# Two-layer graph network: windowed edge attention, then mean edge messages

A Trainium2 kernel in raw Bass, and a series of changes to it. Each change is traced through the code, then its result is given.

The kernel cuts 50000 nodes into 500 tiles of 100, works on batches of ten tiles, and treats each batch as five pairs with a 128-edge window per tile. `steps` issues the first three batches unrolled, loops two batches per `Fori` round, and unrolls the tail; the tensor, scalar and vector engines each run their own `step0` or `step1` and look ahead or behind through `k.plus`. The tensor engine transposes, projects and aggregates into PSUM, the scalar engine applies relu and exp and copies PSUM to SBUF, and the vector engine does index work, statistics, scores and running maxima. Buffers carry a batch or pair parity, and named semaphores such as `L0.idx`, `L0.dv`, `L0.tile` and `L0.mid`, counted per batch by `count`, order the hand-overs. Tiles with more edges than a window, or an unsorted edge list, go through a separate chunked path.

## The inputs

The reference program's inputs, by name, type and shape:

~~~text
x: float32 [50000, 128]
src: int32 [50000]
dst: int32 [50000]
edge_attr_64: float32 [50000, 64]
L0_gnn_Wq: float32 [128, 128]
L0_gnn_bq: float32 [128]
L0_gnn_Wk: float32 [128, 128]
L0_gnn_bk: float32 [128]
L0_gnn_Wv: float32 [128, 128]
L0_gnn_bv: float32 [128]
L0_gnn_Wskip: float32 [128, 128]
L0_gnn_bskip: float32 [128]
L1_gnn_W_kernel: float32 [128, 256]
L1_gnn_W_bias: float32 [256]
L1_gnn_We_kernel: float32 [64, 128]
L1_gnn_We_bias: float32 [128]
~~~

## The kernel

This version passes the check below. Parts that the changes do not touch are left out, as marked.

~~~python
from contextlib import ExitStack
import numpy as np
import concourse.bass as bass
from concourse import mybir
from concourse.alu_op_type import AluOpType as ALU
F32 = mybir.dt.float32
BF16 = mybir.dt.bfloat16
I32 = mybir.dt.int32
ACT = mybir.ActivationFunctionType
AX_X = mybir.AxisListType.X
N, D, E, HEADS, DE = 50000, 128, 50000, 4, 64
CH = D // HEADS
NODES = 100
TILES = N // NODES
WIN = 128
B = 10
BATCHES = TILES // B
PAIRS = B // 2
BH = B * HEADS
FIRST = PAIRS - 1
EPS = 1e-5
BIG = 3.0e38
SCALE = 1.0 / float(np.sqrt(CH))
ROWS = 125
EROWS = E // ROWS
TG = TILES // ROWS
RSQRT_BITS = float(0x5F3759DF)
NEWTON = 3
N_IDX, N_SEG, N_STAT, N_TILE, N_MID, N_FIN = 4, 3, 4 + 3 * NEWTON, 3 * PAIRS, 4, 4 * PAIRS
N_OUT = 3 * PAIRS
STAT_STEPS = N_STAT + 1
T_DVE = (STAT_STEPS + 8, STAT_STEPS + 6)
T_ACT = (3, 2)
T_PE = (2, 2)
C_DVE = (STAT_STEPS + 16, STAT_STEPS + 4)
C_ACT = (4, 2)
C_PE = (5, 2)
NEVER = 2.0 * TILES
class Batch:
    def __init__(self, off, i=None):
        self.off, self.i = off, i
    def plus(self, n):
        return Batch(self.off + n, self.i)
    @property
    def par(self):
        return self.off % 2
    @property
    def known(self):
        return self.i is None
    def count(self, per, n):
        return self.off * per + n if self.known else self.i * (2 * per) + (self.off * per + n)
    def half(self, per, n):
        return (self.off // 2) * per + n if self.known else self.i * per + ((self.off // 2) * per + n)
def wait(eng, sem, value):
    if isinstance(value, int) and value <= 0:
        return
    eng.wait_ge(sem, value)
def pairs_ahead(k, j):
    return k.plus(j // PAIRS), j % PAIRS
def exists(k):
    return not k.known or 0 <= k.off < BATCHES
def steps(eng, body, first, last):
    inner = first + 3
    rounds = (last - 4 - inner) // 2
    for n in range(first, inner):
        body(Batch(n))
    with eng.Fori(0, rounds) as i:
        for n in (inner, inner + 1):
            body(Batch(n, i))
    for n in range(inner + 2 * rounds, last + 1):
        body(Batch(n))
def build(nc, x, edges, ea, Wq, bq, Wk, bk, Wv, bv, Ws, bs, W1, b1, We, be, out):
    x1 = nc.dram_tensor("x1_rows", (N, D), F32, kind="Internal").ap()
    starts_dram = nc.dram_tensor("window_starts", (2 * TG, ROWS), I32, kind="Internal").ap()
    with ExitStack() as ctx:
        def sb(name, shape, dt=F32):
            return ctx.enter_context(nc.sbuf_tensor("sb_" + name, shape, dt))
        def bank(name):
            return ctx.enter_context(nc.psum_tensor("ps_" + name, [128, 512], F32))
        def sem(name):
            return ctx.enter_context(nc.semaphore(name))
        ident = sb("ident", [128, 128])
        iota = sb("iota", [128, NODES])
        n0tab = sb("n0tab", [B, BATCHES])
        rep = sb("rep", [B, BH])
        ones = sb("ones", [128, 128])
        ones_b = sb("ones_b", [128, 128], BF16)
        w0 = sb("w0", [128, 4, D])
# ... lines 89 to 204 left out
                def s(name):
                    return sem(f"L{n}_{name}")
# ... lines 207 to 239 left out
                def s(name):
                    return sem(f"L{n}_long_{name}")
# ... lines 242 to 324 left out
            def features(k):
                p = k.par
                wait(sp, L1.agg, k.plus(-2).count(B, B))
                sp.wait_ge(starts_in, 16)
                for t in range(B):
                    start = sp.value_load(starts[0:1, bass.ds(k.count(B, t), 1)], min_val=0, max_val=E - WIN)
                    sp.dma_start(eaw[:, p, t, 0:DE], ea[bass.ds(start, WIN), :]).then_inc(L1.ea[p], 16)
            def nodes(L, k, table, part):
                p = k.par
                first, last = ((0, 2 * FIRST), (2 * FIRST, B))[part]
                wait(sp, L.tile, k.plus(-2).count(N_TILE, 3 * last // 2))
                rows = table[bass.ds(k.count(B * NODES, first * NODES), (last - first) * NODES), :]
                sp.dma_start(xn[:, p, first:last, :], rows.rearrange("(t n) d -> n t d", n=NODES)
                             ).then_inc(L.xn[part][p], 16)
            def store(L, k, table, done_sem, per):
                p = k.par
                sp.wait_ge(done_sem, k.count(per, per))
                rows = table[bass.ds(k.count(B * NODES, 0), B * NODES), :]
                sp.dma_start(rows.rearrange("(t n) d -> n t d", n=NODES), xo[:, p, :, :]).then_inc(L.stored[p], 16)
# ... lines 344 to 362 left out
            def long_rows(L, S, table):
                def before(i, tile, n):
                    sp.wait_ge(S.dve_tile, i * T_DVE[S.n])
                    sp.sem_inc(S.go, 1)
                    sp.dma_start(xn[:, 0, 0, :], table[bass.ds(tile * NODES, NODES), :]).then_inc(S.rows, 16)
                return before
            def long_edges(S):
                def chunk(c, tile, n):
                    sp.wait_ge(S.dve, n * C_DVE[S.n])
                    sp.sem_inc(S.go, 1)
                    sp.dma_start(chunk_e[:], edges[bass.ds(c * ROWS, ROWS), :]).then_inc(S.edges, 16)
                    if S is S1:
                        sp.dma_start(eaw[0:ROWS, 0, 0, 0:DE], ea[bass.ds(c * ROWS, ROWS), :]).then_inc(S.feat, 16)
                return chunk
            def long_store(S, to):
                def after(i, tile, n):
                    sp.wait_ge(S.dve_tile, i * T_DVE[S.n] + T_DVE[S.n])
                    sp.sem_inc(S.go, 1)
                    sp.dma_start(to[bass.ds(tile * NODES, NODES), :], xo[:, 0, 0, :]).then_inc(S.stored, 16)
                    sp.wait_ge(S.stored, i * 16)
                    sp.sem_inc(S.go, 1)
                return after
# ... lines 385 to 430 left out
            def long_gather(S, table):
                def chunk(c, tile, n):
                    pool.wait_ge(S.edges, n * 16)
                    pool.wait_ge(S.act, n * C_ACT[S.n])
                    pool.sem_inc(S.go, 1)
                    pool.indirect_dma_start(out=xs[0:ROWS, 0, 0, :], out_offset=None, in_=table,
                                            in_offset=bass.IndirectOffsetOnAxis(ap=chunk_e[:, 0:1], axis=0)
                                            ).then_inc(S.gathered, 16)
                return chunk
# ... lines 440 to 445 left out
        def _(dve):
            dve.memset(next_e[:], E).then_inc(list_step, 1)
            dve.memset(weaug[:], 0.0).then_inc(zeroed, 1)
            dve.memset(bsplit[:], 0.0).then_inc(zeroed, 1)
# ... lines 450 to 452 left out
            dve.memset(st[:], 0.0).then_inc(zeroed, 1)
            dve.memset(hT[:], 0.0).then_inc(zeroed, 1)
            dve.memset(alpha[:], 0.0).then_inc(zeroed, 1)
            dve.memset(segm[:, :, 0:WIN + 1:WIN], -BIG).then_inc(zeroed, 1)
            dve.memset(eaw[:], 0.0).then_inc(zeroed, 1)
            dve.wait_ge(zeroed, 10)
# ... lines 459 to 466 left out
            dve.wait_ge(search, 2)
            dve.tensor_reduce(cnt1[:], cmp1[:], AX_X, ALU.add).then_inc(search, 1)
            dve.wait_ge(search, 3)
            dve.tensor_scalar(row_f[:], cnt1[:], -1.0, 0.0, ALU.add, ALU.max)
            dve.tensor_scalar(row_i[:], cnt1[:], -1.0, 0.0, ALU.add, ALU.max).then_inc(search, 1)
            dve.wait_ge(rows_gather, 16 * TG)
            for g in range(TG):
                ins = dve.tensor_scalar(cmp2[:, g, :], row_e[:, g, 1::2], thr[:, g:g + 1], None, ALU.is_lt)
            ins.then_inc(search, 1)
            dve.wait_ge(search, 5)
            dve.tensor_reduce(cnt2[:], cmp2[:], AX_X, ALU.add).then_inc(search, 1)
            dve.wait_ge(search, 6)
            dve.scalar_tensor_tensor(lo_f[:], row_f[:], float(ROWS), cnt2[:], ALU.mult, ALU.add).then_inc(search, 1)
            dve.wait_ge(search, 7)
            dve.tensor_scalar(st_f[:, 0:TG], lo_f[:], float(E - WIN), None, ALU.min)
# ... lines 482 to 486 left out
            dve.tensor_tensor(falls[:, EROWS - 1:EROWS], next_e[:], all_e[:, 2 * EROWS - 1:2 * EROWS], ALU.is_lt
                              ).then_inc(list_step, 1)
            dve.wait_ge(list_step, 2)
            dve.tensor_reduce(falls_any[:], falls[:], AX_X, ALU.max).then_inc(list_step, 1)
            dve.memset(zeros[:], 0.0)
            dve.memset(starts[0:1, 2 * TILES:2 * TILES + 1], E)
            dve.wait_ge(const_load, 16 * 12)
            flat = brow[:].rearrange("o j n -> o (j n)")[:, 0:5 * D]
            dve.tensor_copy(bpart[:, 0, :], flat).then_inc(bias_step, 1)
            dve.wait_ge(bias_step, 1)
            dve.tensor_tensor(bres[:, 0, :], flat, bpart[:, 0, :], ALU.subtract).then_inc(bias_step, 1)
            dve.wait_ge(bias_step, 2)
            dve.tensor_copy(bpart[:, 1, :], bres[:, 0, :]).then_inc(bias_step, 1)
            dve.wait_ge(bias_step, 3)
            dve.tensor_tensor(bres[:, 1, :], bres[:, 0, :], bpart[:, 1, :], ALU.subtract).then_inc(bias_step, 1)
            dve.wait_ge(bias_step, 4)
            dve.tensor_copy(bpart[:, 2, :], bres[:, 1, :]).then_inc(bias_step, 1)
            dve.tensor_tensor(bmsg[:, 0:D], brow[:, 5, :], berow[:], ALU.add).then_inc(bias_step, 1)
            dve.memset(bmsg[:, D:D + 1], 1.0).then_inc(bias_step, 1)
            dve.tensor_copy(w1m[:, 0:D], w1[:, D:2 * D]).then_inc(bias_step, 1)
            def list_long_tiles():
                lo = starts[0:1, TILES:2 * TILES]
                hi = starts[0:1, TILES + 1:2 * TILES + 1]
                dve.wait_ge(starts_in, 16)
                dve.tensor_tensor(run_len, hi, starts[0:1, 0:TILES], ALU.subtract)
                dve.tensor_scalar(chunk_lo[:], lo, 1.0 / ROWS, -1.0, ALU.mult, ALU.add)
                dve.tensor_scalar(chunk_hi[:], hi, 1.0 / ROWS, 2.0, ALU.mult, ALU.add)
                dve.wait_ge(falls_summed, 1)
                dve.tensor_scalar(unsorted[:, 0:1], ps_mT[0:1, 0:1], 1.0, None, ALU.min).then_inc(list_step, 1)
                dve.wait_ge(list_step, 4)
                dve.tensor_scalar(unsorted[:, 1:2], unsorted[:, 0:1], -1.0, 1.0, ALU.mult, ALU.add)
                dve.tensor_scalar(unsorted[:, 2:3], unsorted[:, 0:1], float(EROWS), None, ALU.mult)
                dve.tensor_scalar(is_long, run_len, float(WIN), unsorted[:, 0:1], ALU.is_gt, ALU.max
                                  ).then_inc(list_step, 1)
                dve.wait_ge(list_step, 5)
                dve.tensor_scalar(first_chunk[:], chunk_lo[:], 0.0, unsorted[:, 1:2], ALU.max, ALU.mult)
                dve.tensor_scalar(end_chunk[:], chunk_hi[:], unsorted[:, 2:3], float(EROWS), ALU.max, ALU.min
                                  ).then_inc(list_step, 1)
                dve.tensor_reduce(long_count_f[:], is_long, AX_X, ALU.add).then_inc(list_step, 1)
                dve.tensor_scalar(later, is_long, -NEVER, NEVER, ALU.mult, ALU.add).then_inc(list_step, 1)
                dve.wait_ge(list_step, 8)
                dve.tensor_copy(long_count[:], long_count_f[:]).then_inc(list_step, 1)
                dve.tensor_tensor(later, later, tile_no[:], ALU.add).then_inc(list_step, 1)
                dve.wait_ge(list_step, 10)
                dve.tensor_tensor_scan(later_min[:, ::-1], zeros[:, ::-1], later[:, ::-1], 2 * NEVER,
                                       ALU.add, ALU.min).then_inc(list_step, 1)
                dve.wait_ge(list_step, 11)
                dve.tensor_scalar(next_long[:], later_min[:], float(TILES - 1), None, ALU.min).then_inc(list_step, 1)
            def idx_rows(k):
                p = k.par
                dve.wait_ge(L0.win[p], k.half(16 * B, 16 * B))
                wait(dve, L0.turned_idx, k.plus(-2).count(1, 1))
                wait(dve, L0.spread, k.plus(-2).count(1, 1))
                pairs = rows_i[:, p, :].rearrange("b (e two) -> b e two", two=2)
                dve.tensor_copy(rows_f[:, p, 0, :], pairs[:, :, 0]).then_inc(L0.idx, 1)
                dve.tensor_scalar(rows_f[:, p, 1, :], pairs[:, :, 1], n0tab[:, bass.ds(k.count(1, 0), 1)], None,
                                  ALU.subtract).then_inc(L0.idx, 1)
            def idx_cols(k):
                dve.wait_ge(L0.turned_idx, k.count(1, 1))
                cols = bass.ds(k.count(B, 0), B)
                dve.tensor_copy(src_all[:, cols], ps_misc[:, 0:B]).then_inc(L0.idx, 1)
                dve.tensor_copy(drel_all[:, cols], ps_misc[:, B:2 * B]).then_inc(L0.idx, 1)
            def gather_cols(L, k):
                dve.wait_ge(L0.idx, k.count(N_IDX, 3))
                wait(dve, L.gat[k.par], k.half(16 * B, 0))
                dve.tensor_scalar(src_idx[:, k.par, :], src_all[:, bass.ds(k.count(B, 0), B)], 0, None, ALU.add
                                  ).then_inc(L.cols, 1)
            def segment_mask(k):
                p = k.par
                dve.wait_ge(L0.spread, k.count(1, 1))
                wait(dve, L0.seg, k.plus(-1).count(N_SEG, N_SEG))
                dve.tensor_copy(drep[:], ps_misc[0:BH, 0:WIN]).then_inc(L0.seg, 1)
                dve.wait_ge(L0.seg, k.count(N_SEG, 1))
                dve.tensor_tensor(dne[:], drep[:, 1:WIN], drep[:, 0:WIN - 1], ALU.not_equal).then_inc(L0.seg, 1)
                dve.wait_ge(L0.seg, k.count(N_SEG, 2))
                dve.tensor_scalar(segm[:, p, 1:WIN], dne[:], -BIG, None, ALU.mult).then_inc(L0.seg, 1)
            def members(L, k, first, last, used):
                p, tiles = k.par, last - first
                dve.wait_ge(L0.idx, k.count(N_IDX, 4))
                wait(dve, L.agg, used)
                dve.tensor_tensor(member[:, p, first:last, :],
                                  drel_all[:, bass.ds(k.count(B, first), tiles)].unsqueeze(2)
                                  .to_broadcast([128, tiles, NODES]),
                                  iota[:].unsqueeze(1).to_broadcast([128, tiles, NODES]), ALU.is_equal
                                  ).then_inc(L.member, 1)
            def source_stats(L, k):
                p = k.par
                dve.wait_ge(L.gat[p], k.half(16 * B, 16 * B))
                wait(dve, L.stat, k.plus(-2).count(N_STAT, 1))
                for t in range(B):
                    ins = dve.bn_stats(st[:, p, B + t, :], xs[:, p, t, :])
                ins.then_inc(L.bn, 1)
# ... lines 579 to 621 left out
            def all_stats(L, k):
                source_stats(L, k)
                node_stats(L, k, 0)
                node_stats(L, k, 1)
                for n in range(N_STAT + 1):
                    stat_step(L, k, n)
            def segment_max(k):
                p = k.par
                dve.wait_ge(L0.aT, k.count(1, 1))
                wait(dve, L0.maxT, k.plus(-1).count(1, 1))
                dve.tensor_tensor_scan(fmax[:], segm[:, p, 0:WIN], ps_misc[0:BH, 0:WIN], -BIG, ALU.add, ALU.max
                                       ).then_inc(L0.mid, 1)
                dve.wait_ge(L0.mid, k.count(N_MID, 1))
                dve.tensor_tensor_scan(smax[:, ::-1], segm[:, p, 1:WIN + 1][:, ::-1], fmax[:, ::-1], -BIG,
                                       ALU.add, ALU.max).then_inc(L0.mid, 1)
            def below_max(k):
                p = k.par
                dve.wait_ge(L0.maxT, k.count(1, 1))
                wait(dve, L0.exp, k.plus(-1).count(1, 1))
                dve.tensor_tensor(dl[:], alpha[:, p, 0:BH], ps_misc[:, 0:BH], ALU.subtract).then_inc(L0.mid, 1)
            def weigh(k):
                p = k.par
                dve.wait_ge(L0.exp, k.count(1, 1))
                wait(dve, L0.agg, k.plus(-2).count(PAIRS, PAIRS))
                split = dict(h=HEADS)
                dve.tensor_tensor(vw[:, p, :, 0:D].rearrange("e t (h c) -> e t h c", **split),
                                  qkv[:, p, :, 2 * D:3 * D].rearrange("e t (h c) -> e t h c", **split),
                                  vw[:, p, :, D:D + HEADS].unsqueeze(3).to_broadcast([128, B, HEADS, CH]),
                                  ALU.mult).then_inc(L0.mid, 1)
            def pair_scores(k, j):
                p = k.par
                dve.wait_ge(L0.dv, k.count(PAIRS, j + 1))
                dve.wait_ge(L0.qkv_sb, k.count(B, 2 * j + 2))
                wait(dve, L0.tile, k.count(N_TILE, 3 * j))
                t2 = slice(2 * j, 2 * j + 2)
                dve.tensor_tensor(prod[:], ps_dv[:, 2 * D:4 * D].rearrange("e (t c) -> e t c", t=2),
                                  qkv[:, p, t2, D:2 * D], ALU.mult).then_inc(L0.tile, 1)
                if j == 0:
                    wait(dve, L0.fin, k.plus(-2).count(N_FIN, N_FIN))
                dve.tensor_tensor(xsk[:, p, t2, :], xn[:, p, t2, :],
                                  ps_dv[0:NODES, 0:2 * D].rearrange("e (t c) -> e t c", t=2), ALU.add
                                  ).then_inc(L0.tile, 1)
                dve.wait_ge(L0.tile, k.count(N_TILE, 3 * j + 1))
                if j == 0:
                    wait(dve, L0.mid, k.plus(-2).count(N_MID, 3))
                dve.tensor_reduce(alpha[:, p, 2 * HEADS * j:2 * HEADS * (j + 1)],
                                  prod[:].rearrange("e t (h c) -> e (t h) c", h=HEADS), AX_X, ALU.add
                                  ).then_inc(L0.tile, 1)
            def out_step(k, j, n):
# ... lines 671 to 673 left out
                if n == 0:
                    dve.wait_ge(L0.agg, k.count(PAIRS, j + 1))
                wait(dve, L0.fin, k.count(N_FIN, 4 * j + n))
                if n == 0:
# ... lines 678 to 690 left out
            def step0(k):
                this, prev, nxt, nxt2, nxt3 = (exists(k.plus(n)) for n in (0, -1, 1, 2, 3))
                def out_and_stats(j, first):
                    for n in range(4):
                        if prev:
                            out_step(k.plus(-1), j, n)
                        if nxt and first is not None and first + n <= N_STAT:
                            stat_step(L0, k.plus(1), first + n)
                if prev:
                    pair_scores(k.plus(-1), PAIRS - 1)
                if nxt:
                    node_stats(L0, k.plus(1), 0)
                if prev:
                    segment_max(k.plus(-1))
                if nxt:
                    node_stats(L0, k.plus(1), 1)
                    stat_step(L0, k.plus(1), 0)
                if this:
                    pair_scores(k, 0)
                if nxt:
                    for n in (1, 2, 3):
                        stat_step(L0, k.plus(1), n)
                if prev:
                    below_max(k.plus(-1))
                if nxt:
                    for n in (4, 5, 6, 7):
                        stat_step(L0, k.plus(1), n)
                if prev:
                    weigh(k.plus(-1))
                if nxt:
                    for n in (8, 9):
                        stat_step(L0, k.plus(1), n)
                if this:
                    pair_scores(k, 1)
                out_and_stats(0, 10)
                if nxt:
                    segment_mask(k.plus(1))
                if nxt3:
                    idx_rows(k.plus(3))
                if nxt3:
                    idx_cols(k.plus(3))
                    gather_cols(L0, k.plus(3))
                out_and_stats(1, None)
                if this:
                    pair_scores(k, 2)
                out_and_stats(2, None)
                if nxt:
                    members(L0, k.plus(1), 0, 6, k.plus(-1).count(PAIRS, 3))
                out_and_stats(3, None)
                if this:
                    pair_scores(k, 3)
                out_and_stats(4, None)
                if nxt:
                    members(L0, k.plus(1), 6, B, k.plus(-1).count(PAIRS, PAIRS))
                if nxt2:
                    source_stats(L0, k.plus(2))
            for n in range(2):
                idx_rows(Batch(n))
                idx_cols(Batch(n))
                gather_cols(L0, Batch(n))
            segment_mask(Batch(0))
            idx_rows(Batch(2))
            idx_cols(Batch(2))
            list_long_tiles()
            members(L0, Batch(0), 0, 6, 0)
            members(L0, Batch(0), 6, B, 0)
            all_stats(L0, Batch(0))
            gather_cols(L0, Batch(2))
            source_stats(L0, Batch(1))
            steps(dve, step0, 0, BATCHES)
            def sum_step(k, j, n):
                p, q = k.par, (k.par * PAIRS + j) % 2
                t2 = slice(2 * j, 2 * j + 2)
                a = ps_self[q][0:NODES, 0:2 * D].rearrange("n (t c) -> n t c", t=2)
                m = ps_msg[q][0:NODES, 0:2 * (D + 4)].rearrange("n (t c) -> n t c", t=2)
                if n == 0:
# ... lines 767 to 769 left out
                elif n == 1:
                    dve.tensor_scalar(deg[:], m[:, :, D:D + 1], 1.0, None, ALU.max).then_inc(L1.tile, 1)
                else:
                    dve.wait_ge(L1.tile, k.count(N_OUT, 3 * j + 2))
# ... lines 774 to 781 left out
                def sums(j, first):
                    for n in range(3):
                        sum_step(k, j, n)
                        if nxt and first is not None:
                            stat_step(L1, k.plus(1), first + n)
# ... lines 787 to 832 left out
            def long_source_stats(S, n, first):
                base = n * C_DVE[S.n] + first
                dve.wait_ge(S.gathered, n * 16)
                dve.bn_stats(st[0:ROWS, 0, 1, :], xs[0:ROWS, 0, 0, :]).then_inc(S.dve, 1)
                for m in range(STAT_STEPS):
                    dve.wait_ge(S.dve, base + (1 + m))
                    stat_math(m, 0, slice(1, 2)).then_inc(S.dve, 1)
            def long_chunk0(c, tile, n):
                S, base = S0, n * C_DVE[0] + (STAT_STEPS + 4)
                long_members(S, tile, n)
                dve.wait_ge(S.dve, n * C_DVE[0] + 2)
                dve.tensor_scalar(outside[:], member[0:ROWS, 0, 0, :], -1.0, BIG, ALU.add, ALU.mult).then_inc(S.dve, 1)
                long_source_stats(S, n, 3)
                dve.wait_ge(S.act, n * C_ACT[0] + 3)
# ... lines 847 to 849 left out
                dve.tensor_reduce(alpha[0:ROWS, 0, 0:HEADS], prod[0:ROWS, 0, :].rearrange("e (h c) -> e h c", h=HEADS),
                                  AX_X, ALU.add).then_inc(S.dve, 1)
                dve.wait_ge(S.dve, base + 2)
                for h in range(HEADS):
# ... lines 854 to 857 left out
                dve.tensor_reduce(chunk_max[:], ps_agg[0:NODES, 0:HEADS * ROWS].rearrange("n (h e) -> n h e", h=HEADS),
                                  AX_X, ALU.max).then_inc(S.dve, 1)
                dve.wait_ge(S.dve, base + 4)
                dve.tensor_tensor(new_max[:], run_max[:], chunk_max[:], ALU.max).then_inc(S.dve, 1)
                dve.wait_ge(S.dve, base + 5)
                dve.tensor_tensor(max_step[:], run_max[:], new_max[:], ALU.subtract).then_inc(S.dve, 1)
                dve.wait_ge(S.dve, base + 6)
                dve.tensor_copy(run_max[:], new_max[:]).then_inc(S.dve, 1)
                dve.wait_ge(S.pe, n * C_PE[0] + 4)
                dve.tensor_tensor(dl[0:ROWS, 0:HEADS], alpha[0:ROWS, 0, 0:HEADS], ps_misc[0:ROWS, 0:HEADS],
                                  ALU.subtract).then_inc(S.dve, 1)
                dve.wait_ge(S.dve, base + 8)
                dve.tensor_scalar(dl[0:ROWS, 0:HEADS], dl[0:ROWS, 0:HEADS], 0.0, None, ALU.min).then_inc(S.dve, 1)
                dve.wait_ge(S.act, n * C_ACT[0] + 4)
                dve.tensor_tensor(vw[0:ROWS, 0, 0, 0:D].rearrange("e (h c) -> e h c", h=HEADS),
                                  qkv[0:ROWS, 0, 0, 2 * D:3 * D].rearrange("e (h c) -> e h c", h=HEADS),
                                  vw[0:ROWS, 0, 0, D:D + HEADS].unsqueeze(2).to_broadcast([ROWS, HEADS, CH]),
                                  ALU.mult).then_inc(S.dve, 1)
                dve.tensor_tensor(acc[:, 0:D].rearrange("n (h c) -> n h c", h=HEADS),
                                  acc[:, 0:D].rearrange("n (h c) -> n h c", h=HEADS),
                                  rescale[:].unsqueeze(2).to_broadcast([NODES, HEADS, CH]), ALU.mult)
                dve.tensor_tensor(acc[:, D:D + HEADS], acc[:, D:D + HEADS], rescale[:], ALU.mult).then_inc(S.dve, 1)
                dve.wait_ge(S.dve, base + 11)
                dve.wait_ge(S.pe, n * C_PE[0] + 5)
# ... lines 882 to 895 left out
            def long_chunk1(c, tile, n):
                long_members(S1, tile, n)
                long_source_stats(S1, n, 2)
                dve.wait_ge(S1.pe, n * C_PE[1] + 2)
                dve.tensor_tensor(acc[:], acc[:], ps_msg[0][0:NODES, 0:D + HEADS], ALU.add).then_inc(S1.dve, 1)
            def long_finish1(i, tile, n):
                dve.wait_ge(S1.dve, n * C_DVE[1])
                dve.tensor_scalar(deg[:, 0, :], acc[:, D:D + 1], 1.0, None, ALU.max).then_inc(S1.dve_tile, 1)
                dve.wait_ge(S1.dve_tile, i * T_DVE[1] + (STAT_STEPS + 5))
                dve.scalar_tensor_tensor(xo[:, 0, 0, :], acc[:, 0:D], deg[:, 0, :], yself[:, 0, :],
                                         ALU.mult, ALU.add).then_inc(S1.dve_tile, 1)
            long_tiles(dve, L0, S0, long_node_stats(S0), long_chunk0, long_finish0)
            dve.wait_ge(long_done[0], 1)
# ... lines 909 to 916 left out
        def _(act):
            def relu_pair(L, k, j, freed_sem, freed):
                p, q = k.par, (k.par * PAIRS + j) % 2
                if j == 0:
                    act.wait_ge(L.shift, k.count(1, 1))
                wait(act, freed_sem, freed)
                for t in range(2):
                    n = 2 * j + t
                    nc.scalar.activation(hn[:, q, t, :], xn[:, p, n, :], ACT.Relu,
                                         scale=rstd[0:NODES, p, n:n + 1], bias=shift[0:NODES, p, n:n + 1]
                                         ).then_inc(L.relu, 1)
                    nc.scalar.activation(hs[:, q, t, :], xs[:, p, n, :], ACT.Relu,
                                         scale=rstd[:, p, B + n:B + n + 1], bias=shift[:, p, B + n:B + n + 1]
                                         ).then_inc(L.relu, 1)
            def copy_hT(k, j):
                q = (k.par * PAIRS + j) % 2
                act.wait_ge(L0.hT, k.count(PAIRS, j + 1))
                wait(act, L0.dv, k.plus(-1).count(PAIRS, j + 1))
                src = ps_hT[q][:, :].rearrange("c (t s n) -> c t s n", t=2, s=2)
                nc.scalar.copy(hT[:, j, :, 0, 0:NODES], src[:, :, 0, 0:NODES])
                nc.scalar.copy(hT[:, j, :, 1, :], src[:, :, 1, :]).then_inc(L0.hT_sb, 1)
            def copy_qkv(k, j):
                p = k.par
                for t in range(2 * j, 2 * j + 2):
                    act.wait_ge(L0.qkv, k.count(B, t + 1))
                    if t == 0:
                        wait(act, L0.mid, k.plus(-2).count(N_MID, 4))
                    nc.scalar.copy(qkv[:, p, t, :], ps_qkv[t % 2][:, 0:3 * D]).then_inc(L0.qkv_sb, 1)
            def copy_memberT(k, g):
                t, n = 4 * g, min(4, B - 4 * g)
                act.wait_ge(L0.mT, k.count(3, g + 1))
                if g == 0:
                    wait(act, L0.dv, k.plus(-2).count(PAIRS, PAIRS))
                nc.scalar.copy(memberT[:, k.par, t:t + n, :],
                               ps_mT[0:NODES, 0:n * WIN].rearrange("n (t e) -> n t e", e=WIN)).then_inc(L0.mT_sb, 1)
            def exps(k):
                p = k.par
                act.wait_ge(L0.mid, k.count(N_MID, 3))
                wait(act, L0.agg, k.plus(-2).count(PAIRS, PAIRS))
                nc.scalar.activation(vw[:, p, :, D:D + HEADS], dl[:].rearrange("e (t h) -> e t h", h=HEADS),
                                     ACT.Exp, scale=SCALE).then_inc(L0.exp, 1)
            def step0(k):
                this, prev = exists(k), exists(k.plus(-1))
                for j in range(PAIRS):
                    ahead, a = pairs_ahead(k, j + 1)
                    if exists(ahead) and (this or a >= 1):
                        copy_hT(ahead, a)
                    if this and j == 0:
                        copy_memberT(k, 1)
                    ahead, a = pairs_ahead(k, j + 2)
                    if exists(ahead) and (this or a >= 2):
                        relu_pair(L0, ahead, a, L0.hT, ahead.count(PAIRS, a - 1))
                    if this:
                        copy_qkv(k, j)
                    if this and j == 0:
                        copy_memberT(k, 2)
                    if prev and j == 1:
                        exps(k.plus(-1))
                if exists(k.plus(1)):
                    copy_memberT(k.plus(1), 0)
            act.wait_ge(zeroed, 11)
            relu_pair(L0, Batch(0), 0, L0.hT, 0)
            copy_hT(Batch(0), 0)
            relu_pair(L0, Batch(0), 1, L0.hT, 0)
            copy_memberT(Batch(0), 0)
            steps(act, step0, 0, BATCHES)
            def copy_agg(k, t):
                act.wait_ge(L1.agg, k.count(B, t + 1))
                wait(act, L1.qkv, k.count(B, t - 1))
                nc.scalar.copy(aggT[:, t % 2, :, :],
                               ps_t1[t % 2][:, 0:3 * NODES].rearrange("c (s n) -> c s n", s=3)
                               ).then_inc(L1.hT_sb, 1)
            def step1(k):
                for j in range(PAIRS):
                    ahead, a = pairs_ahead(k, j + 2)
                    if exists(ahead):
# ... lines 993 to 997 left out
            def long_turned_rows(S):
                def before(i, tile, n):
# ... lines 1000 to 1002 left out
                    act.wait_ge(S.pe_tile, i * T_PE[S.n] + 1)
                    nc.scalar.copy(hT[:, 0, 0, 0, 0:NODES], ps_hT[0][:, 0:NODES]).then_inc(S.act_tile, 1)
                    if S is S0:
                        act.wait_ge(S.pe_tile, i * T_PE[0] + 2)
                        nc.scalar.copy(qkv[0:NODES, 0, 0, 0:D], ps_qkv[0][0:NODES, 0:D]).then_inc(S.act_tile, 1)
                return before
            def long_relu(S, n):
                act.wait_ge(S.dve, n * C_DVE[S.n] + (STAT_STEPS + 4 - S.n))
                nc.scalar.activation(hs[0:ROWS, 0, 0, :], xs[0:ROWS, 0, 0, :], ACT.Relu, scale=rstd[0:ROWS, 0, 1:2],
                                     bias=shift[0:ROWS, 0, 1:2]).then_inc(S.act, 1)
# ... lines 1013 to 1023 left out
            def long_chunk1(c, tile, n):
                long_relu(S1, n)
                act.wait_ge(S1.pe, n * C_PE[1] + 1)
                nc.scalar.copy(aggT[:, 0, 1:3, :], ps_t1[1][:, 0:2 * NODES].rearrange("c (s n) -> c s n", s=2)
                               ).then_inc(S1.act, 1)
# ... lines 1029 to 1031 left out
            copy_agg(Batch(0), 0)
            copy_agg(Batch(0), 1)
            relu_pair(L1, Batch(0), 1, L1.agg, 0)
            steps(act, step1, 0, BATCHES - 1)
            long_tiles(act, L1, S1, long_turned_rows(S1), long_chunk1, None)
        @block.tensor
        def _(pe):
            pe.wait_ge(search, 1)
            pe.wait_ge(const_made, 10)
            nc.tensor.matmul(ps_misc[0:ROWS, 0:EROWS], ones[0:1, 0:ROWS], heads_f[:], start=True, stop=True
                             ).then_inc(heads_spread, 1)
            pe.wait_ge(search, 8)
            nc.tensor.transpose(ps_misc[0:2 * TG, 0:ROWS], st_f[:], ident[0:ROWS, 0:ROWS]).then_inc(starts_turned, 1)
            pe.wait_ge(list_step, 3)
            nc.tensor.matmul(ps_mT[0:1, 0:1], falls_any[:], ones[0:ROWS, 0:1], start=True, stop=True
                             ).then_inc(falls_summed, 1)
            pe.wait_ge(bias_placed, 32)
            pe.wait_ge(bias_step, 8)
            pe.wait_ge(const_load, 16 * 12)
            pe.wait_ge(search, 9)
            pe.wait_ge(zeroed, 11)
            def turn_idx(k):
                p = k.par
                pe.wait_ge(L0.idx, k.count(N_IDX, 2))
                if k.known and k.off < 3:
                    wait(pe, L0.idx, k.plus(-1).count(N_IDX, N_IDX))
                wait(pe, L0.seg, k.plus(-2).count(N_SEG, 1))
                pe.sem_inc(L0.small_turn, 1)
                nc.tensor.transpose(ps_misc[:, 0:B], rows_f[:, p, 0, :], ident[0:B, 0:B])
                nc.tensor.transpose(ps_misc[:, B:2 * B], rows_f[:, p, 1, :], ident[0:B, 0:B]
                                    ).then_inc(L0.turned_idx, 1)
            def spread_rows(k):
                wait(pe, L0.mid, k.plus(-2).count(N_MID, 3))
                if k.known and k.off < 2:
                    pe.wait_ge(L0.idx, k.plus(1).count(N_IDX, N_IDX))
                nc.tensor.matmul(ps_misc[0:BH, 0:WIN], rep[:], rows_f[:, k.par, 1, :], start=True, stop=True
                                 ).then_inc(L0.spread, 1)
            def turn_members(k, g):
                p, t = k.par, 4 * g
                if g < 2:
                    pe.wait_ge(L0.member, k.count(2, g + 1))
                wait(pe, L0.mT_sb, k.count(3, g))
                for n in range(min(4, B - t)):
                    last = nc.tensor.transpose(ps_mT[0:NODES, n * WIN:(n + 1) * WIN], member[:, p, t + n, :], ident[:])
                last.then_inc(L0.mT, 1)
            def turn_h(k, j):
                q = (k.par * PAIRS + j) % 2
                pe.wait_ge(L0.relu, k.count(2 * B, 4 * j + 4))
                wait(pe, L0.hT_sb, k.count(PAIRS, j - 1))
                out4 = ps_hT[q][:, :].rearrange("c (t s n) -> c t s n", t=2, s=2)
                for t in range(2):
                    nc.tensor.transpose(out4[:, t, 0, 0:NODES], hn[:, q, t, :], ident[0:NODES, 0:NODES])
                    last = nc.tensor.transpose(out4[:, t, 1, :], hs[:, q, t, :], ident[:])
                last.then_inc(L0.hT, 1)
            def project(k, j):
                pe.wait_ge(L0.hT_sb, k.count(PAIRS, j + 1))
                for t in range(2):
                    n = 2 * j + t
# ... lines 1090 to 1097 left out
            def skip_and_qe(k, j):
# ... lines 1099 to 1109 left out
                for t in range(2):
                    last = nc.tensor.matmul(ps_dv[:, (2 + t) * D:(3 + t) * D], memberT[:, p, 2 * j + t, :],
                                            qkv[0:NODES, p, 2 * j + t, 0:D], start=True, stop=True)
                last.then_inc(L0.dv, 1)
            def turn_alpha(k):
                wait(pe, L0.fin, k.plus(-1).count(N_FIN, 4 * 3 + 3))
                pe.wait_ge(L0.tile, k.count(N_TILE, N_TILE))
                if k.known and k.off == 0:
                    pe.wait_ge(L0.idx, k.plus(3).count(N_IDX, N_IDX))
                if not exists(k.plus(1)):
                    wait(pe, L0.seg, k.count(N_SEG, 1))
                nc.tensor.transpose(ps_misc[:, 0:WIN], alpha[:, k.par, :], ident[:]).then_inc(L0.aT, 1)
            def turn_max(k):
                pe.wait_ge(L0.mid, k.count(N_MID, 2))
                pe.sem_inc(L0.small_turn, 1)
                nc.tensor.transpose(ps_misc[:, 0:BH], smax[:], ident[0:BH, 0:BH]).then_inc(L0.maxT, 1)
            def aggregate(k, j):
                p = k.par
                pe.wait_ge(L0.mid, k.count(N_MID, 4))
                if j == 1 and exists(k.plus(4)):
                    pe.wait_ge(L0.idx, k.plus(4).count(N_IDX, N_IDX))
                elif j == 1 and exists(k.plus(2)):
                    pe.wait_ge(L0.seg, k.plus(2).count(N_SEG, 1))
                wait(pe, L0.fin, k.count(N_FIN, 4 * j - 5 if j > 1 else -1))
                for t in range(2):
                    last = nc.tensor.matmul(ps_pair[j % 2][0:NODES, t * (D + 4):(t + 1) * (D + 4)],
                                            member[:, p, 2 * j + t, :], vw[:, p, 2 * j + t, :],
                                            start=True, stop=True)
                last.then_inc(L0.agg, 1)
            def step0(k):
                this, prev = exists(k), exists(k.plus(-1))
                for j in range(PAIRS):
                    ahead, a = pairs_ahead(k, j + 1)
                    if this and exists(ahead):
                        turn_h(ahead, a)
                    if this and j == 0:
                        turn_members(k, 1)
                    if prev:
                        for n in ((), (), (0,), (1, 2), (3, 4))[j]:
                            aggregate(k.plus(-1), n)
                    behind, a = pairs_ahead(k, j - 1)
                    if exists(behind) and (this or j == 0):
                        skip_and_qe(behind, a)
                    if j == 2 and exists(k.plus(1)):
                        spread_rows(k.plus(1))
                    if this:
                        project(k, j)
                    if this and j == 0:
                        turn_members(k, 2)
                    if j == 2 and exists(k.plus(3)):
                        turn_idx(k.plus(3))
                    if prev and j == 0:
                        turn_alpha(k.plus(-1))
                    if prev and j == 1:
                        turn_max(k.plus(-1))
                if exists(k.plus(1)):
                    turn_members(k.plus(1), 0)
# ... lines 1167 to 1185 left out
            def project1(k, t):
                j, q = t // 2, (k.par * PAIRS + t // 2) % 2
                pe.wait_ge(L1.hT_sb, k.count(B, t + 1))
                if t % 2 == 0:
                    wait(pe, L1.tile, k.count(3 * PAIRS, 3 * (j - 1)))
                a = ps_self[q][0:NODES, (t % 2) * D:(t % 2 + 1) * D]
                nc.tensor.matmul(a, aggT[:, t % 2, 0, :], w1[:, 0:D], start=True, stop=False)
# ... lines 1193 to 1196 left out
            def step1(k):
                for j in range(PAIRS):
                    ahead, a = pairs_ahead(k, j + 1)
                    for t in range(2):
                        project1(k, 2 * j + t)
                        if exists(ahead):
                            turn_and_sum(ahead, 2 * a + t)
# ... lines 1204 to 1261 left out
_ORDER = ["x", "edges", "edge_attr_64", "L0_gnn_Wq", "L0_gnn_bq", "L0_gnn_Wk", "L0_gnn_bk", "L0_gnn_Wv", "L0_gnn_bv",
          "L0_gnn_Wskip", "L0_gnn_bskip", "L1_gnn_W_kernel", "L1_gnn_W_bias", "L1_gnn_We_kernel", "L1_gnn_We_bias"]
def kernel(**inputs):
# ... lines 1265 to 1270 left out
    args = [nc.dram_tensor(n, a.shape, mybir.dt.from_np(a.dtype), kind="ExternalInput").ap() for n, a in ins.items()]
    out = nc.dram_tensor("out_rows", (N, D), F32, kind="ExternalOutput").ap()
# ... lines 1273 to 1276 left out
~~~

## The check

Each version is built for the chip and then run in the instruction-level simulator with its race detector on. The run must end, and the outputs must be finite and agree with the reference within bounds. A version can fail by a data race (a PSUM bank conflict among them), a semaphore race, a deadlock, NaN or inf, wrong values, a read of memory that it has not written, or a refusal by the build. The simulator fills memory that was never written with NaN and refuses most reads of bytes that still belong to an earlier tile.

## Change 1, to the kernel above

~~~diff
--- before.py
+++ after.py
@@ -61,7 +61,7 @@
     return not k.known or 0 <= k.off < BATCHES
 def steps(eng, body, first, last):
     inner = first + 3
-    rounds = (last - 4 - inner) // 2
+    rounds = (last - 2 - inner) // 2
     for n in range(first, inner):
         body(Batch(n))
     with eng.Fori(0, rounds) as i:
@@ -727,18 +727,18 @@
                     segment_mask(k.plus(1))
                 if nxt3:
                     idx_rows(k.plus(3))
+                if this:
+                    pair_scores(k, 2)
                 if nxt3:
                     idx_cols(k.plus(3))
                     gather_cols(L0, k.plus(3))
                 out_and_stats(1, None)
-                if this:
-                    pair_scores(k, 2)
                 out_and_stats(2, None)
                 if nxt:
                     members(L0, k.plus(1), 0, 6, k.plus(-1).count(PAIRS, 3))
-                out_and_stats(3, None)
                 if this:
                     pair_scores(k, 3)
+                out_and_stats(3, None)
                 out_and_stats(4, None)
                 if nxt:
                     members(L0, k.plus(1), 6, B, k.plus(-1).count(PAIRS, PAIRS))
~~~

The change gives `steps` one more looped round and, in the vector engine's `step0`, moves `pair_scores(k, 2)` ahead of `idx_cols` and `pair_scores(k, 3)` ahead of `out_and_stats(3, None)`. Two things are to be checked: whether every batch that a looped body reaches through `k.plus` exists, and whether `L0.dv` for pair 2 can arrive before `idx_cols` raises the `L0.idx` count that `aggregate` awaits.

For `steps(dve, step0, 0, BATCHES)`, `inner` is 3 and the rounds become (50 - 2 - 3) // 2 = 22, so the loop covers batches 3 to 46. The vector engine's `step0` reaches `k.plus(3)`, which for batch 46 is batch 49, and that exists. `steps` issues batches 0, 1 and 2 ahead of its loop, so step 1 comes before any added round.

In step 1 the vector engine's `idx_rows(k.plus(3))` brings `L0.idx` from 16 to 18. Next on its queue is `pair_scores(k, 2)`, which awaits `L0.dv` at 5 + 3 = 8. The eighth increment comes from `skip_and_qe(behind, a)` in the tensor engine's iteration j = 3. Ahead of it in that iteration stands `aggregate(k.plus(-1), n)` with n = 1, which awaits `k.plus(4).count(N_IDX, N_IDX)` = 20.

The last two `L0.idx` increments are those of `idx_cols`, queued behind `pair_scores(k, 2)`. The vector engine holds `L0.idx` at 18 until `L0.dv` is 8, and the tensor engine holds `L0.dv` at 7 until `L0.idx` is 20. Step 0 escapes because `prev` is false there; step 1 deadlocks.

Verdict: it deadlocks.

Result: the version deadlocked.

~~~text
DeadlockException: Deadlock detected!
simulate(): machine quiescent with 15 timeline(s) still parked — deadlock:
  Core 0: PE waits for DVE, DVE waits for PE.
  The program has branches, so an instruction said to be still to come may never run.
  Core 0: PE is stuck at I-9241 (Matmult, kernel.py:1135): L0_idx_step (Sem129) is 18 and must be >= 20. DVE I-4514 (TensorCopy, kernel.py:547) would add 1, but comes 4 instructions after I-4508, where DVE is stuck; 13 more instructions would add to it.
  Core 0: DVE is stuck at I-4508 (EventSemaphore, just before kernel.py:657): L0_skip_and_qe_ready (Sem147) is 7 and must be >= 8. PE I-9254 (Matmult, kernel.py:1111) would add 1, but comes 11 instructions after I-9241, where PE is stuck; 32 more instructions would add to it.
[cut]
~~~

## Change 2, to the kernel above

~~~diff
--- before.py
+++ after.py
@@ -958,14 +958,14 @@
             def step0(k):
                 this, prev = exists(k), exists(k.plus(-1))
                 for j in range(PAIRS):
+                    ahead, a = pairs_ahead(k, j + 2)
+                    if exists(ahead) and (this or a >= 2):
+                        relu_pair(L0, ahead, a, L0.hT, ahead.count(PAIRS, a - 1))
                     ahead, a = pairs_ahead(k, j + 1)
                     if exists(ahead) and (this or a >= 1):
                         copy_hT(ahead, a)
                     if this and j == 0:
                         copy_memberT(k, 1)
-                    ahead, a = pairs_ahead(k, j + 2)
-                    if exists(ahead) and (this or a >= 2):
-                        relu_pair(L0, ahead, a, L0.hT, ahead.count(PAIRS, a - 1))
                     if this:
                         copy_qkv(k, j)
                     if this and j == 0:
@@ -1053,9 +1053,9 @@
             def turn_idx(k):
                 p = k.par
                 pe.wait_ge(L0.idx, k.count(N_IDX, 2))
-                if k.known and k.off < 3:
-                    wait(pe, L0.idx, k.plus(-1).count(N_IDX, N_IDX))
+                wait(pe, L0.idx, k.plus(-1).count(N_IDX, N_IDX))
                 wait(pe, L0.seg, k.plus(-2).count(N_SEG, 1))
+                wait(pe, L0.mid, k.plus(-4).count(N_MID, 3))
                 pe.sem_inc(L0.small_turn, 1)
                 nc.tensor.transpose(ps_misc[:, 0:B], rows_f[:, p, 0, :], ident[0:B, 0:B])
                 nc.tensor.transpose(ps_misc[:, B:2 * B], rows_f[:, p, 1, :], ident[0:B, 0:B]
~~~

The change issues `relu_pair` before `copy_hT` in the scalar engine's `step0`, and makes `turn_idx` wait on `L0.idx` for every batch and additionally on `L0.mid`. Two things are to be checked: whether the `L0.shift` and `L0.hT` counts `relu_pair` awaits can be reached without the `copy_hT` now behind it, and whether the vector engine reaches `turn_idx`'s awaited counts before blocking on `L0.turned_idx`.

Number the running pair P = 5k + j. In that iteration `relu_pair` serves pair P + 2 and `copy_hT` pair P + 1. `relu_pair` awaits P + 1 increments of `L0.hT`, so `turn_h` of pair P. That transpose awaits the relu of P and P - 1 increments of `L0.hT_sb`, ending with the copy of pair P - 2; earlier iterations, or the calls ahead of `steps`, issued both. `L0.shift` is awaited only for a = 0, at j = 3. The vector engine issues every `stat_step` of that batch before `pair_scores(k, 2)`, behind the last scores of the batch before, its `weigh`, whose `exps` the scalar engine issued at j = 1, and the scores of pairs 0 and 1 of batch k, while the copy now waiting behind is pair 4's.

`turn_idx` already awaits `k.count(N_IDX, 2)` = 4k + 2, and the widened wait asks for 4k. At j = 2 of step s, `turn_idx(k.plus(3))` asks `L0.mid` for 4(s - 1) + 3, but `aggregate(k.plus(-1), 0)`, earlier in that iteration, awaited 4(s - 1) + 4. In step 0 the value is -1 and `wait` returns. The vector engine issues `below_max`, `weigh` and `idx_rows` before `idx_cols` awaits `L0.turned_idx`, so both added waits are met.

Verdict: it passes the check.

Result: the version passed the check.

## Change 3, to the kernel above

~~~diff
--- before.py
+++ after.py
@@ -727,6 +727,8 @@
                     segment_mask(k.plus(1))
                 if nxt3:
                     idx_rows(k.plus(3))
+                if this:
+                    pair_scores(k, 2)
                 if nxt3:
                     idx_cols(k.plus(3))
                     gather_cols(L0, k.plus(3))
~~~

The change adds a call of `pair_scores(k, 2)` between `idx_rows` and `idx_cols` in the vector engine's `step0`, keeping the existing call after `out_and_stats(1, None)`. Two things are to be checked: whether `L0.tile` still advances by `N_TILE` per batch as its waiters assume, and whether `L0.dv` for pair 2 can arrive before `idx_cols` raises the `L0.idx` count that `aggregate` awaits.

Each `pair_scores` call raises `L0.tile` three times. For pair j of batch k, `prod[:]` is written behind a wait for 15k + 3j and read by `tensor_reduce` behind 15k + 3j + 1. With pair 2 scored twice, a batch adds 18. In step 0, pairs 0 and 1 bring the count to 6 and the added call to 9. The kept call then rewrites `prod[:]` behind a wait for 6 and reads it behind a wait for 7, both long met, so no wait orders that read after that write. The Trainium skill's page "VectorE: DVE Perf Modes" says the drain does not make a same-engine read-after-write safe. `nodes` is misled too: the 12 that frees `xn` tiles 0 to 7 arrives before pair 3 reads its two.

In step 0 `prev` is false, so no `aggregate` precedes `skip_and_qe` of pair 2, and `L0.dv` reaches 3 without `idx_cols`. From step 1, `aggregate` of pair 1 stands ahead of it and awaits `idx_cols`, queued behind the added call, which closes a circle. Step 0 comes first, so the unordered read of `prod[:]` is met first.

Verdict: it fails with a data race.

Result: the version failed with a data race.

~~~text
RaceCondition: Single-core race (core 0)
READ(sb_prod) without proper synchronization with prior op WRITE(sb_prod) which is DVE instruction #169, but this READ is only synchronized with DVE instructions through #166.
Prior Instruction I-5004 : DVE TensorTensor wait:S[L0_tile_step]>=6 out=[dt.float32@sb_prod_set:[[256, 128], [1, 256]]] in=[dt.float32@ps_b4_set+256:[[512, 128], [1, 256]], dt.float32@sb_qkv_set+1664:[[7680, 128], [384, 2], [1, 128]]] op=AluOpType.mult  update:S[L0_tile_step]++1
Current Instruction I-5007 : DVE TensorReduce wait:S[L0_tile_step]>=7 out=[dt.float32@sb_alpha_set+16:[[256, 128], [1, 8]]] in=[dt.float32@sb_prod_set:[[256, 128], [32, 8], [1, 32]]] op=AluOpType.add axis=AxisListType.X  update:S[L0_tile_step]++1
~~~
